# A change to a kernel

A Trainium2 kernel in Tile. Each change is traced through the code before it is run; then its result is given, and at the end why.

## The inputs

From the reference program:

~~~python
kernel_name = 'mk_conv_preact_d4_conv_nchw128_4a3cc7'
~~~

The reference program's inputs, by name, type and shape:

~~~text
x: float32 [8, 128, 64, 64]
L0_conv_conv_w: float32 [64, 64, 3, 3]
L0_conv_conv_b: float32 [64]
L0_conv_expand_w: float32 [64, 128]
L0_conv_concat_w: float32 [128, 64]
L0_conv_concat_b: float32 [64]
L0_conv_ln_g: float32 [64]
L0_conv_ln_b: float32 [64]
L0_conv_in_w: float32 [64, 256]
L0_conv_in_b: float32 [256]
L0_conv_conv1d_w: float32 [3, 128]
L0_conv_conv1d_b: float32 [128]
L0_conv_xproj_w: float32 [128, 36]
L0_conv_dt_w: float32 [4, 128]
L0_conv_dt_b: float32 [128]
L0_conv_A_log: float32 [128, 16]
L0_conv_D_ssm: float32 [128]
L0_conv_out_w: float32 [128, 64]
L0_conv_out_b: float32 [64]
L1_conv_w_down: float32 [128, 128, 9]
L1_conv_w_up: float32 [128, 128, 9]
L1_conv_w_right: float32 [128, 128, 9]
L1_conv_w_left: float32 [128, 128, 9]
L2_conv_w1: float32 [128, 128, 5, 1]
L2_conv_w3: float32 [128, 1, 3, 1]
L2_conv_w4: float32 [128, 3, 1, 8]
L3_conv_offset_w: float32 [27, 128, 3, 3]
L3_conv_offset_b: float32 [27]
L3_conv_dcn_w: float32 [128, 128, 3, 3]
L3_conv_dcn_b: float32 [128]
L3_conv_gamma: float32 [128]
L3_conv_beta: float32 [128]
~~~

## The kernel

This version passes the check below. Parts that the changes do not touch are left out, as marked.

~~~python
from contextlib import ExitStack
import numpy as np
import concourse.bass as bass
import concourse.tile as tile
from concourse import mybir
from concourse._compat import with_exitstack
from concourse.masks import make_identity
F32 = mybir.dt.float32
I32 = mybir.dt.int32
AF = mybir.ActivationFunctionType
ALU = mybir.AluOpType
PSUM = bass.MemoryType.PSUM
DRAM = bass.MemoryType.DRAM
P = 128
B, C, H, W = 8, 128, 64, 64
HW = H * W
NB2 = B // 2
GC, D, DI, N, R, KC = 64, 64, 128, 16, 4, 3
T = 512
TR = T // W
NCH = HW // T
KK = 9
SIDE = H + 3
NT = HW // P
@with_exitstack
def conv_preact_kernel(ctx: ExitStack, tc: tile.TileContext, a: dict, out: bass.AP):
    nc = tc.nc
    x_in = a["x"].rearrange("b c h w -> b c (h w)")
    y_out = out.rearrange("b c h w -> b c (h w)")
    const = ctx.enter_context(tc.tile_pool(name="const", bufs=1))
    small = ctx.enter_context(tc.tile_pool(name="small", bufs=2))
    dram = ctx.enter_context(tc.tile_pool(name="dram", bufs=1, space=DRAM))
    ident = const.tile([P, P], F32, name="ident")
    make_identity(nc, ident)
    gmat = const.tile([P, P], F32, name="gmat")
    nc.gpsimd.memset(gmat, 0.25)
    gview = gmat.rearrange("p (g q) -> p g q", q=4)
    nc.gpsimd.affine_select(
        out=gview, in_=gview, pattern=[[-4, 32], [0, 4]], compare_op=ALU.is_ge,
        fill=0.0, base=0, channel_multiplier=1,
    )
    nc.gpsimd.affine_select(
        out=gview, in_=gview, pattern=[[4, 32], [0, 4]], compare_op=ALU.is_ge,
        fill=0.0, base=3, channel_multiplier=-1,
    )
    eps = const.tile([P, 1], F32, name="eps")
    nc.gpsimd.memset(eps, 1e-5)
    x1d = [dram.tile([C, HW], F32, name=f"x1d{b}") for b in range(B)]
    x3d = [dram.tile([C, HW], F32, name=f"x3d{b}") for b in range(B)]
    tables = [dram.tile([SIDE * SIDE, 4 * C], F32, name=f"table{b}") for b in range(B)]
    def group_stats(src, psum, tag):
        st = small.tile([P, 8, 6], F32, name="gn_st")
        for i in range(8):
            nc.vector.bn_stats(st[:, i, :], src[:, i * 512 : (i + 1) * 512])
        mv = small.tile([P, 2], F32, name="gn_mv")
        nc.vector.bn_aggr(mv, st.rearrange("p a s -> p (a s)"))
        ps = psum.tile([P, 512], F32, tag=tag, name="gn_ps")
        nc.tensor.matmul(ps[:, 0:1], lhsT=gmat, rhs=mv[:, 0:1], start=True, stop=True)
        gm = small.tile([P, 1], F32, name="gn_mean")
        nc.vector.tensor_copy(gm, ps[:, 0:1])
        dm = small.tile([P, 1], F32, name="gn_dm")
        nc.vector.tensor_sub(dm, mv[:, 0:1], gm)
        vv = small.tile([P, 1], F32, name="gn_vv")
        nc.vector.scalar_tensor_tensor(vv, dm, dm, mv[:, 1:2], ALU.mult, ALU.add)
        nc.tensor.matmul(ps[:, 1:2], lhsT=gmat, rhs=vv, start=True, stop=True)
        sd = small.tile([P, 1], F32, name="gn_sd")
        nc.scalar.activation(sd, ps[:, 1:2], AF.Sqrt, bias=eps)
        rs = small.tile([P, 1], F32, name="gn_rs")
        nc.vector.reciprocal(rs, sd)
        return gm, rs
    def rows(ap):
        return ap.rearrange("p (r w) -> p r w", w=W)
    norm1 = const.tile([P, B, 2], F32, name="norm1")
    layer0(tc, a, ident, gmat, x_in, x1d, norm1)
    big = ctx.enter_context(tc.tile_pool(name="big", bufs=1))
    X = [big.tile([P, NB2, HW], F32, name=f"X{i}") for i in range(2)]
    def slot(b):
        return X[b // NB2][:, b % NB2, :]
    for b in range(B):
        nc.sync.dma_start(slot(b), x1d[b])
        nc.vector.tensor_scalar(
            slot(b), slot(b), norm1[:, b, 0:1], norm1[:, b, 1:2], ALU.subtract, ALU.mult
        )
    layer1(tc, a, X)
    layer2_and_samples(tc, a, ident, slot, x1d, x3d, tables, group_stats, rows)
    layer3(tc, a, ident, eps, slot, x3d, tables, y_out)
def layer0(tc, a, ident, gmat, x_in, x1d, norm1):
    nc = tc.nc
    CH = 2 * T
    CR = CH // W
    NCK = HW // CH
# ... lines 92 to 100 stand in the diff
            for sl, src in parts:
                nc.sync.dma_start(t[sl], src)
            return t
        ALL, LO, HI = slice(0, P), slice(0, 64), slice(64, P)
        both = lambda src: ((LO, src), (HI, src))
        expand_t = load("expand_t", [P, D], (ALL, a["expand_t"]))
        concat_w = load("concat_w", [P, D], (ALL, a["concat_w"]))
        in_w = load("in_w", [P, 2 * DI], *both(a["in_w"]))
        xproj_w = load("xproj_w", [DI, R + 2 * N], (ALL, a["xproj_w"]))
        xdt_t = load("xdt_t", [R, DI], (slice(0, R), a["xdt_t"]))
        dt_w = load("dt_w", [R, DI], (slice(0, R), a["dt_w"]))
        concat_b = load("concat_b", [P, 1], *both(a["concat_b"]))
        ln_g = load("ln_g", [P, 1], *both(a["ln_g"]))
        ln_b = load("ln_b", [P, 1], *both(a["ln_b"]))
        in_b = load("in_b", [DI, 2], (ALL, a["in_b"]))
        c1_w = load("c1_w", [DI, KC], (ALL, a["conv1d_w"]))
        c1_rows = load("c1_rows", [P, KC * DI], (ALL, a["conv1d_rows"].to_broadcast([P, KC * DI])))
        c1_b = load("c1_b", [DI, 1], (ALL, a["conv1d_b"]))
        dt_b = load("dt_b", [DI, 1], (ALL, a["dt_b"]))
        d_ssm = load("d_ssm", [DI, 1], (ALL, a["D_ssm"]))
        a_neg = load("a_neg", [DI, N], (ALL, a["A_log"]))
# ... lines 122 to 135 stand in the diff
                return pg.tile([P, T], F32, tag="g", name=name)
            avg = wp.tile([P, P], F32, name="avg")
            nc.gpsimd.memset(avg, 0.0)
            nc.gpsimd.memset(avg[LO, 0:D], 1.0 / D)
            nc.gpsimd.memset(avg[HI, D:P], 1.0 / D)
            ps = ps_g("ps_ec")
            nc.tensor.matmul(ps[LO, 0:D], lhsT=expand_t, rhs=concat_w, start=True, stop=True)
            ec = wp.tile([D, D], F32, name="ec")
            nc.vector.tensor_copy(ec, ps[LO, 0:D])
            row = wp.tile([D, 1], F32, name="row")
            nc.vector.reduce_sum(row, ec, axis=mybir.AxisListType.X)
            nc.vector.tensor_scalar_mul(row, row, -1.0 / D)
            ecc = wp.tile([D, D], F32, name="ecc")
            nc.vector.tensor_scalar_add(ecc, ec, row)
            ps = ps_g("ps_cb")
            nc.tensor.matmul(ps[:, 0:1], lhsT=avg, rhs=concat_b, start=True, stop=True)
            cbc = wp.tile([P, 1], F32, name="cbc")
            nc.vector.tensor_sub(cbc, concat_b, ps[:, 0:1])
            ps = ps_g("ps_ib")
            for i in range(2):
                nc.tensor.matmul(
                    ps[:, i : i + 1], lhsT=in_w[LO, i * DI : (i + 1) * DI], rhs=ln_b[LO], start=True, stop=True
                )
            nc.vector.tensor_add(in_b, in_b, ps[:, 0:2])
            nc.vector.tensor_scalar_mul(in_w, in_w, ln_g)
            w_k = wp.tile([P, KC, DI], F32, name="w_k")
            nc.vector.tensor_mul(
                w_k, c1_rows.rearrange("p (k i) -> p k i", i=DI), in_w[:, 0:DI].unsqueeze(1).to_broadcast([P, KC, DI])
            )
            b_xc = wp.tile([DI, KC], F32, name="b_xc")
            nc.vector.tensor_copy(b_xc[:, 0:1], c1_w[:, 2:3])
            for i in (1, 2):
                nc.vector.tensor_add(b_xc[:, i : i + 1], b_xc[:, i - 1 : i], c1_w[:, 2 - i : 3 - i])
            nc.vector.tensor_scalar(b_xc, b_xc, in_b[:, 0:1], c1_b, ALU.mult, ALU.add)
            ps = ps_g("ps_dt")
            nc.tensor.matmul(ps[:, 0:DI], lhsT=xdt_t, rhs=dt_w, start=True, stop=True)
            w_dt = wp.tile([DI, DI], F32, name="w_dt")
            nc.vector.tensor_copy(w_dt, ps[:, 0:DI])
            w_bc = wp.tile([DI, 2, 8, N], F32, name="w_bc")
            for i in range(2):
                nc.vector.tensor_copy(
                    w_bc[:, i], xproj_w[:, R + i * N : R + (i + 1) * N].unsqueeze(1).to_broadcast([DI, 8, N])
                )
            nc.scalar.activation(a_neg, a_neg, AF.Exp)
            nc.vector.tensor_scalar_mul(a_neg, a_neg, -1.0)
            quad = wp.tile([P, 32], F32, name="quad")
            nc.vector.tensor_copy(quad, ident[:, 0:32])
            for j in range(1, 4):
                nc.vector.tensor_add(quad, quad, ident[:, 32 * j : 32 * j + 32])
            m_u = wp.tile([P, 4, 8, N], F32, name="m_u")
            nc.vector.tensor_copy(
                m_u, quad.rearrange("p (r d) -> p r d", d=8).unsqueeze(3).to_broadcast([P, 4, 8, N])
            )
            m_dt = wp.tile([P, 4, 8, N], F32, name="m_dt")
            nc.vector.tensor_mul(
                m_dt, m_u, a_neg.unsqueeze(1).unsqueeze(1).to_broadcast([P, 4, 8, N])
            )
            m_y = wp.tile([P, 4, 32], F32, name="m_y")
            nc.gpsimd.memset(m_y, 1.0)
            nc.gpsimd.affine_select(
                out=m_y, in_=m_y, pattern=[[128, 4], [-16, 32]], compare_op=ALU.is_ge,
                fill=0.0, base=0, channel_multiplier=1,
            )
            nc.gpsimd.affine_select(
# ... lines 200 to 222 stand in the diff
                st = w2.tile([P, 8, 6], F32, name="st0")
                def part(i):
                    xs = w2.tile([P, T], F32, name="x_st")
                    nc.sync.dma_start(xs, x_in[b][:, i * T : (i + 1) * T])
                    at_next = lambda: nc.vector.bn_stats(st[:, i, :], xs)
                    return at_next
                def done():
                    mv = w2.tile([P, 2], F32, name="mv0")
# ... lines 231 to 243 stand in the diff
                t0 = 16 * c
                s = S[c] = {}
                lo, hi = max(0, r0 - 1), min(H, r0 + CR + 1)
                first = lo - (r0 - 1)
                n_rows = hi - lo
                def load_x():
                    s["xr"] = w2.tile([P, CR + 2, W], F32, name="xr", bufs=4)
                    nc.sync.dma_start(
                        s["xr"][:, first : first + n_rows, :], x_in[b].rearrange("p (r w) -> p r w", w=W)[:, lo:hi, :]
                    )
                def normalize():
                    gm, rs = norm0[b]
                    s["xn"] = w2.tile([P, CR + 2, W], F32, name="xn", bufs=4)
                    sl = slice(first, first + n_rows)
                    nc.vector.tensor_scalar(s["xn"][:, sl, :], s["xr"][:, sl, :], gm, rs, ALU.subtract, ALU.mult)
# ... lines 259 to 278 stand in the diff
                        nc.gpsimd.memset(q[LO, 0 : KC - 1], 0.0)
                    nc.gpsimd.tensor_mul(q[:, KC - 1 :], s["tc"], s["sq"])
                def t_edge():
                    q = s["q"]
# ... lines 283 to 352 stand in the diff
                def y_mul(h):
                    y = s["y", h]
                    nc.gpsimd.tensor_mul(y, y, s["zs"][:, h])
# ... lines 356 to 364 stand in the diff
                            q0 = r0 + 8 * h
# ... lines 366 to 385 stand in the diff
                    res = res.rearrange("p h t -> p (h t)")
                    nc.gpsimd.tensor_add(res, res, xr)
                    nc.sync.dma_start(x1d[b][:, g * CH : (g + 1) * CH], res)
                def out_stats():
                    if g == 0:
                        s["st"] = w2.tile([P, 8, 6], F32, name="st1")
                    else:
# ... lines 393 to 450 stand in the diff
                if r == 0 and j0 == 0:
                    s["carry", h] = w2.tile([P, 4, 4], F32, name="carry")
                nc.vector.tensor_mul(
                    st["bc"], st["bc"], s["bc", h][:, 0].unsqueeze(1).to_broadcast([P, 2, T])
                )
                hb = st["hb"] = w2.tile([P, 2, T], F32, name="hb", bufs=5)
                for j in (0, 1):
                    if h:
                        start = s["carry", 0][:, r, j0 + j : j0 + j + 1]
                    elif c % NCK:
                        start = S[c - 1]["carry", 1][:, r, j0 + j : j0 + j + 1]
                    else:
                        start = 0.0
                    nc.vector.tensor_tensor_scan(
                        hb[:, j, :], st["da"][:, j, :], st["bc"][:, j, :], start, ALU.mult, ALU.add
                    )
            def step_carry(i):
                c, h, r, j0 = where(i)
                nc.scalar.copy(S[c]["carry", h][:, r, j0 : j0 + 2], steps[i]["hb"][:, :, T - 1])
            def step_weigh(i):
                c, h, r, j0 = where(i)
                hb = steps[i]["hb"]
                nc.gpsimd.tensor_mul(hb, hb, S[c]["bc", h][:, 1].unsqueeze(1).to_broadcast([P, 2, T]))
            def round_sum(i):
                c, h, r, _ = where(i)
                if r == 0:
                    S[c]["ps_y", h] = py.tile([DI, T], F32, name="ps_y")
                for j in range(4):
                    nc.tensor.matmul(
                        S[c]["ps_y", h][32 * j : 32 * j + 32, :],
                        lhsT=m_y[:, r, :],
                        rhs=steps[i + j // 2]["hb"][:, j % 2, :],
                        start=(r == 0), stop=(r == 3),
                    )
            n_steps = 16 * total
# ... lines 486 to 499 stand in the diff
                    step_weigh(i - 1)
                for what in events.pop(i, ()):
# ... lines 502 to 507 stand in the diff
    with ExitStack() as ctx:
        wp = ctx.enter_context(tc.tile_pool(name="l1w", bufs=1))
        pp = ctx.enter_context(tc.tile_pool(name="l1ps", bufs=2, space=PSUM))
        for name in ("w_down", "w_up", "w_right", "w_left"):
            w = wp.tile([P, K, P], F32, name=name)
            nc.sync.dma_start(w, a[name])
            if name in ("w_down", "w_up"):
                views = [v.rearrange("p b (h w) -> p b h w", w=W) for v in X]
            else:
                views = [v.rearrange("p b (h w) -> p b w h", w=W) for v in X]
            reverse = name in ("w_up", "w_left")
            for s in range(1, H):
                cur = H - 1 - s if reverse else s
                prev = cur + 1 if reverse else cur - 1
                for i, v in enumerate(views):
                    ps = pp.tile([P, NB2, W], F32, tag=f"ps{i}", name=f"ps{i}")
                    for k in [PAD] + [k for k in range(K) if k != PAD]:
                        c0, c1 = max(0, PAD - k), min(W, W + PAD - k)
                        nc.tensor.matmul(
                            ps[:, :, c0:c1],
                            lhsT=w[:, k, :],
                            rhs=v[:, :, prev, c0 + k - PAD : c1 + k - PAD],
                            start=(k == PAD),
                            stop=(k == K - 1),
                        )
                    nc.vector.scalar_tensor_tensor(
                        v[:, :, cur, :], ps, 0.0, v[:, :, cur, :], ALU.max, ALU.add
                    )
def layer2_and_samples(tc, a, ident, slot, x1d, x3d, tables, group_stats, rows):
    nc = tc.nc
    with ExitStack() as ctx:
        wp = ctx.enter_context(tc.tile_pool(name="l2w", bufs=1))
        w2 = ctx.enter_context(tc.tile_pool(name="l2", bufs=2))
        pp = ctx.enter_context(tc.tile_pool(name="l2ps", bufs=4, space=PSUM))
        po = ctx.enter_context(tc.tile_pool(name="l2om", bufs=1, space=PSUM))
        w1 = wp.tile([P, 5, P], F32, name="w1")
        nc.sync.dma_start(w1, a["w1"])
        w3 = wp.tile([P, 3], F32, name="w3")
        nc.sync.dma_start(w3, a["w3"])
        w4s = wp.tile([P, 3, 8], F32, name="w4s")
        nc.sync.dma_start(w4s, a["w4"])
        w4 = wp.tile([P, 3, P], F32, name="w4")
        for k in range(3):
            nc.vector.tensor_copy(
                w4[:, k, :].rearrange("p (i g) -> p i g", g=8),
                w4s[:, k, :].unsqueeze(1).to_broadcast([P, 16, 8]),
            )
        offw = wp.tile([P, KK, 3 * KK], F32, name="offw")
        nc.sync.dma_start(offw, a["offset_w"])
        offb = wp.tile([3 * KK, 1], F32, name="offb")
        nc.sync.dma_start(offb, a["offset_b"])
        base_i = wp.tile([P, NT, 3, 3, 2], I32, name="base_i")
        for half in range(2):
            sl = slice(half * 64, half * 64 + 64)
            nc.gpsimd.iota(
                base_i[sl, :, :, :, 0], pattern=[[2, NT], [1, 3], [0, 3]],
                base=half - 1, channel_multiplier=0,
            )
            nc.gpsimd.iota(
                base_i[sl, :, :, :, 1], pattern=[[0, NT], [0, 3], [1, 3]],
                base=-1, channel_multiplier=1,
            )
        base = wp.tile([P, NT, 2 * KK], F32, name="base")
        nc.vector.tensor_copy(base, base_i.rearrange("p t i j c -> p t (i j c)"))
        zero = wp.tile([SIDE, 2, C], F32, name="zero")
        nc.gpsimd.memset(zero, 0.0)
        for b in range(B):
            tab = tables[b].rearrange("(y x) (q c) -> x y q c", x=SIDE, c=C)
            for q in range(4):
                gone = []
                for d in (q // 2, q % 2):
                    gone.append([(0, 2 - d), (2 - d + H, SIDE)])
# ... lines 580 to 587 left out
        t1 = wp.tile([P, H + 2, W], F32, name="t1")
        nc.gpsimd.memset(t1, 0.0)
        for b in range(B):
# ... lines 591 to 597 left out
            gm, rs = group_stats(xb, pp, "ps")
            xf = w2.tile([P, HW], F32, tag="xn", name="xn2", bufs=1)
            nc.vector.tensor_scalar(xf, xb, gm, rs, ALU.subtract, ALU.mult)
            xn = rows(xf)
            for g in range(NCH):
                r0 = g * TR
                ps = pp.tile([P, TR, W], F32, tag="ps", name="ps_t1")
                for k in (2, 0, 1, 3, 4):
                    o0, o1 = max(0, 2 - k - r0), min(TR, H + 2 - k - r0)
                    i0 = r0 + k - 2
                    nc.tensor.matmul(
                        ps[:, o0:o1, :],
                        lhsT=w1[:, k, :],
                        rhs=xn[:, i0 + o0 : i0 + o1, :],
# ... lines 612 to 614 left out
                nc.scalar.copy(t1[:, 1 + r0 : 1 + r0 + TR, :], ps)
            for g in range(NCH):
                r0 = g * TR
                t3 = w2.tile([P, TR, W], F32, name="t3")
                nc.vector.tensor_scalar_mul(t3, t1[:, r0 : r0 + TR, :], w3[:, 0:1])
                for k in (1, 2):
                    nc.vector.scalar_tensor_tensor(
                        t3, t1[:, r0 + k : r0 + k + TR, :], w3[:, k : k + 1], t3,
                        ALU.mult, ALU.add,
                    )
                ps = pp.tile([P, TR, W], F32, tag="ps", name="ps_t4")
                for k in (1, 0, 2):
                    dx = 2 * (k - 1)
                    c0, c1 = max(0, -dx), min(W, W - dx)
                    nc.tensor.matmul(
                        ps[:, :, c0:c1],
                        lhsT=w4[:, k, :],
                        rhs=xn[:, r0 : r0 + TR, c0 + dx : c1 + dx],
# ... lines 633 to 639 left out
            gm, rs = group_stats(xb, pp, "ps")
            xf = w2.tile([P, HW], F32, tag="xn", name="xn3", bufs=1)
            nc.vector.tensor_scalar(xf, xb, gm, rs, ALU.subtract, ALU.mult)
            xn = rows(xf)
            tab = tables[b].rearrange("(y x) (q c) -> x y q c", x=SIDE, c=C)
            for t0 in range(0, NT, 4):
                ps = pp.tile([P, 4, P], F32, tag="ps", name="ps_tok")
# ... lines 647 to 650 left out
                nc.scalar.copy(tok, ps)
                for q in range(4):
                    dy, dx = q // 2, q % 2
                    for r in range(2):
                        y0 = 2 * t0 + r + 2 - dy
                        nc.sync.dma_start(
                            tab[2 - dx : 2 - dx + W, y0 : y0 + 7 : 2, q, :],
                            tok[r * W : (r + 1) * W, :, :],
                        )
            om = w2.tile([P, NT, 3 * KK], F32, name="om", bufs=1)
            om_ps = [po.tile([P, NT // 2, 3 * KK], F32, tag=f"om{i}", name=f"om{i}") for i in range(2)]
            for g in range(NCH):
                r0 = g * TR
                ps = pp.tile([P, TR, W], F32, tag="ps", name="ps_off")[0 : 3 * KK]
                for k in [4] + [k for k in range(KK) if k != 4]:
                    dy, dx = k // 3 - 1, k % 3 - 1
                    o0, o1 = max(0, -(r0 + dy)), min(TR, H - r0 - dy)
                    c0, c1 = max(0, -dx), min(W, W - dx)
                    nc.tensor.matmul(
                        ps[:, o0:o1, c0:c1],
                        lhsT=offw[:, k, :],
                        rhs=xn[:, r0 + dy + o0 : r0 + dy + o1, c0 + dx : c1 + dx],
# ... lines 673 to 676 left out
                nc.scalar.activation(omc, ps.rearrange("p r w -> p (r w)"), AF.Identity, bias=offb)
# ... lines 678 to 684 left out
            for i, ps in enumerate(om_ps):
                nc.vector.tensor_copy(om[:, i * (NT // 2) : (i + 1) * (NT // 2), :], ps)
            pos = w2.tile([P, NT, 2 * KK], F32, name="pos", bufs=1)
            nc.vector.tensor_add(pos, om[:, :, 0 : 2 * KK], base)
            nc.vector.tensor_scalar(pos, pos, -2.0, float(H), ALU.max, ALU.min)
            fi = w2.tile([P, NT, 2 * KK], I32, name="fi", bufs=1)
            nc.vector.tensor_copy(fi, pos)
            fl = w2.tile([P, NT, 2 * KK], F32, name="fl", bufs=1)
            nc.vector.tensor_copy(fl, fi)
            up = w2.tile([P, NT, 2 * KK], F32, name="up", bufs=1)
# ... lines 695 to 699 left out
            nc.vector.tensor_scalar(w_lo, w_hi, -1.0, 1.0, ALU.mult, ALU.add)
# ... lines 701 to 705 left out
            lin = w2.tile([P, NT, KK], F32, name="lin", bufs=1)
            nc.vector.scalar_tensor_tensor(lin, fy, float(SIDE), fx, ALU.mult, ALU.add)
            nc.vector.tensor_scalar_add(idx, lin, float(2 * SIDE + 2))
            mask = w2.tile([P, NT, KK], F32, name="mask", bufs=1)
            nc.scalar.activation(mask, om[:, :, 2 * KK :], AF.Sigmoid)
            for dy, wy in enumerate((yx(w_lo)[0], yx(w_hi)[0])):
                mw = w2.tile([P, NT, KK], F32, name="mw", bufs=1)
                nc.vector.tensor_mul(mw, mask, wy)
                for dx, wx in enumerate((yx(w_lo)[1], yx(w_hi)[1])):
# ... lines 715 to 720 left out
def layer3(tc, a, ident, eps, slot, x3d, tables, y_out):
# ... lines 722 to 724 left out
    with ExitStack() as ctx:
        wp = ctx.enter_context(tc.tile_pool(name="l3w", bufs=1))
# ... lines 727 to 732 left out
        st = wp.tile([P, B * NCH, 6], F32, name="bn_st")
        with tc.tile_pool(name="l3m", bufs=1) as mp, tc.tile_pool(name="l3", bufs=2) as w2, tc.tile_pool(
            name="l3ps", bufs=2, space=PSUM
        ) as pp, tc.tile_pool(name="l3pr", bufs=1, space=PSUM) as pr_pool:
# ... lines 737 to 739 left out
            def begin(b):
# ... lines 741 to 744 left out
                nc.scalar.copy(wgt, wgt0)
                views[b] = idx, wgt
            def sample(b, t, k0, wps, samp, col):
                idx, _ = views[b]
                got = w2.tile([P, G3, 4, C], F32, name="got", bufs=7)
# ... lines 750 to 771 left out
                nc.scalar.copy(samp[:, k0 : k0 + G3, col : col + P], ps)
            def convolve(b, t0, samp):
                ps = pp.tile([P, PAIR * P], F32, name="ps_o")
# ... lines 775 to 778 left out
                nc.scalar.activation(
                    slot(b)[:, t0 * P : (t0 + PAIR) * P], ps, AF.Identity, bias=dcn_b
                )
            with tc.manual_schedule():
# ... lines 783 to 785 left out
                for b in range(B):
                    _, wgt = views[b]
                    for t0 in range(0, NT, PAIR):
                        if t0 == NT // 2 and b + 1 < B:
                            begin(b + 1)
                        if t0 % WT == 0:
                            wps = pp.tile([P, WT, KK, 4], F32, name="wps")
                            nc.scalar.copy(wps, wgt[:, t0 : t0 + WT, :, :])
# ... lines 794 to 800 left out
                        later.setdefault(step + 1, []).append(
                            lambda b=b, t0=t0, samp=samp: convolve(b, t0, samp)
                        )
                        if (t0 + PAIR) * P % T == 0:
                            g = (t0 + PAIR) * P // T - 1
                            later.setdefault(step + 4, []).append(
                                lambda b=b, g=g: nc.vector.bn_stats(
                                    st[:, b * NCH + g, :], slot(b)[:, g * T : (g + 1) * T]
# ... lines 809 to 813 left out
        mv = wp.tile([P, 2], F32, name="bn_mv")
        nc.vector.bn_aggr(mv, st.rearrange("p a s -> p (a s)"))
        sc = wp.tile([P, 1], F32, name="bn_sc")
        nc.scalar.activation(sc, mv[:, 1:2], AF.Sqrt, bias=eps)
        nc.vector.reciprocal(sc, sc)
        nc.vector.tensor_mul(sc, sc, gamma)
        with tc.tile_pool(name="l3e", bufs=4) as ep:
            E = 2 * T
            for b in range(B):
                for g in range(HW // E):
# ... lines 824 to 827 left out
                    nc.vector.tensor_scalar(v, v, mv[:, 0:1], sc, ALU.subtract, ALU.mult)
                    nc.scalar.activation(v, v, AF.Identity, bias=beta)
# ... lines 830 to 832 left out
def layouts(i):
    col = lambda v: v.reshape(-1, 1)
    return {
        "x": i["x"],
        "conv_w": i["L0_conv_conv_w"].transpose(1, 2, 3, 0).reshape(GC, 9, GC),
        "conv_b": col(i["L0_conv_conv_b"]),
        "expand_t": i["L0_conv_expand_w"].transpose(1, 0),
        "concat_w": i["L0_conv_concat_w"],
        "concat_b": col(i["L0_conv_concat_b"]),
        "ln_g": col(i["L0_conv_ln_g"]),
        "ln_b": col(i["L0_conv_ln_b"]),
        "in_w": i["L0_conv_in_w"],
        "in_b": i["L0_conv_in_b"].reshape(2, DI).transpose(1, 0),
# ... lines 846 to 851 left out
        "dt_b": col(i["L0_conv_dt_b"]),
        "A_log": i["L0_conv_A_log"],
        "D_ssm": col(i["L0_conv_D_ssm"]),
        "out_w": i["L0_conv_out_w"],
        "out_b": col(i["L0_conv_out_b"]),
# ... lines 857 to 870 left out
def kernel(**inputs):
# ... lines 872 to 874 left out
    arrays, args = {}, {}
    for name, v in layouts({k: np.asarray(v) for k, v in inputs.items()}).items():
        v = np.ascontiguousarray(v)
        arrays[f"in_{name}"] = v
        args[name] = nc.dram_tensor(f"in_{name}", v.shape, mybir.dt.from_np(v.dtype), kind="ExternalInput").ap()
    out = nc.dram_tensor("out", (B, C, H, W), F32, kind="ExternalOutput").ap()
    with tile.TileContext(nc) as tc:
        conv_preact_kernel(tc, args, out)
    return _run(nc, [arrays], core_ids=[0]).results[0]["out"]
~~~

## The check

Each version is built for the chip and then run in the instruction-level simulator with its race detector on. The run must end, and the outputs must be finite and agree with the reference within bounds. A version can fail by a data race, a semaphore race, a deadlock, NaN or inf, wrong values, a read of memory that it has not written, or a refusal by the build. The simulator fills memory that was never written with NaN and refuses most reads of bytes that still belong to an earlier tile. Tile gives a tile its slot at its first write; tiles of one tag take their slots in the order in which the code first writes them, while other ready work may be reordered; a deadlock over slots is found when the kernel is built.

## Change 1, to the kernel above

~~~diff
--- before.py
+++ after.py
@@ -92,9 +92,9 @@
     with ExitStack() as ctx:
         wp = ctx.enter_context(tc.tile_pool(name="l0w", bufs=1))
         w2 = ctx.enter_context(tc.tile_pool(name="l0", bufs=2))
-        pbc = ctx.enter_context(tc.tile_pool(name="l0bc", bufs=2, space=PSUM))
+        pu = ctx.enter_context(tc.tile_pool(name="l0u", bufs=2, space=PSUM))
+        pdt = ctx.enter_context(tc.tile_pool(name="l0dt", bufs=1, space=PSUM))
         py = ctx.enter_context(tc.tile_pool(name="l0y", bufs=1, space=PSUM))
-        pcv = ctx.enter_context(tc.tile_pool(name="l0cv", bufs=2, space=PSUM))
         pg = ctx.enter_context(tc.tile_pool(name="l0g", bufs=1, space=PSUM))
         def load(name, shape, *parts):
             t = wp.tile(shape, F32, name=name)
@@ -122,14 +122,10 @@
         conv = load("conv", [P, 9, GC], (HI, a["conv_w"]))
         out_w = load("out_w", [DI, D], (ALL, a["out_w"]))
         out_b = load("out_b", [P, 1], *both(a["out_b"]))
-        bias = [
-            load("bias0", [P, 1], (HI, a["conv_b"])),
-            load("bias1", [P, 1], (LO, a["conv_b"])),
-        ]
+        conv_b = load("conv_b", [P, 1], *both(a["conv_b"]))
         with tc.manual_schedule():
-            nc.scalar.preload_act_table_set("natural_log_exp_and_others")
-            nc.vector.tensor_add(bias[0][LO], out_b[LO], concat_b[LO])
-            nc.vector.tensor_add(bias[1][HI], out_b[HI], concat_b[HI])
+            nc.scalar.preload_act_table_set("exp_and_others")
+            nc.vector.tensor_add(out_b, out_b, concat_b)
             eps = wp.tile([P, 1], F32, name="eps0")
             nc.gpsimd.memset(eps, 1e-5)
             def ps_g(name):
@@ -200,23 +196,33 @@
                 out=m_y, in_=m_y, pattern=[[-128, 4], [16, 32]], compare_op=ALU.is_ge,
                 fill=0.0, base=15, channel_multiplier=-1,
             )
-            def norms(mv, gm, rs, name):
+            def norm_product(mv, gm, name):
                 ps = ps_g("ps_gn")
                 nc.tensor.matmul(ps[:, 0:1], lhsT=gmat, rhs=mv[:, 0:1], start=True, stop=True)
                 nc.vector.tensor_copy(gm, ps[:, 0:1])
-                dm = w2.tile([P, 2], F32, name=f"{name}_dm")
+                dm = w2.tile([P, 3], F32, name=f"{name}_dm")
                 nc.vector.tensor_sub(dm[:, 0:1], mv[:, 0:1], gm)
                 nc.vector.scalar_tensor_tensor(
                     dm[:, 1:2], dm[:, 0:1], dm[:, 0:1], mv[:, 1:2], ALU.mult, ALU.add
                 )
                 ps = ps_g("ps_gv")
                 nc.tensor.matmul(ps[:, 0:1], lhsT=gmat, rhs=dm[:, 1:2], start=True, stop=True)
-                nc.scalar.activation(dm[:, 0:1], ps[:, 0:1], AF.Ln, bias=eps)
-                nc.scalar.activation(rs, dm[:, 0:1], AF.Exp, scale=-0.5)
+                nc.vector.tensor_copy(dm[:, 2:3], ps[:, 0:1])
+                return dm[:, 2:3]
             total = B * NCK
             norm0 = {}
             S = {}
             events = {}
+            variances = []
+            def logs(halves):
+                for e, ln in halves:
+                    nc.scalar.activation(ln, e, AF.Ln, bias=1.0)
+                for v, _ in variances:
+                    nc.scalar.activation(v, v, AF.Ln, bias=eps)
+                nc.scalar.preload_act_table_set("exp_and_others")
+                for v, rs in variances:
+                    nc.scalar.activation(rs, v, AF.Exp, scale=-0.5)
+                variances.clear()
             def at(when, what):
                 events.setdefault(when, []).append(what)
             def plan_stats(b, t0):
@@ -231,13 +237,13 @@
                     nc.vector.bn_aggr(mv, st.rearrange("p a s -> p (a s)"))
                     gm = w2.tile([P, 1], F32, name="gm0")
                     rs = w2.tile([P, 1], F32, name="rs0")
-                    norms(mv, gm, rs, "n0")
+                    variances.append((norm_product(mv, gm, "n0"), rs))
                     norm0[b] = gm, rs
                 for i in range(8):
                     box = {}
                     at(t0 + 2 * i, lambda i=i, box=box: box.update(f=part(i)))
                     at(t0 + 2 * i + 3, lambda box=box: box["f"]())
-                at(t0 + 19, done)
+                at(t0 + 20, done)
             def plan_chunk(c):
                 b, g = c // NCK, c % NCK
                 r0 = g * CR
@@ -259,20 +265,18 @@
                 def half_x(h, rows=LO):
                     return s["xn"][rows, 1 + 8 * h : 9 + 8 * h, :].rearrange("p r w -> p (r w)")
                 def t_product():
-                    s["ps_t"] = ps_g("ps_t")
+                    ps = ps_g("ps_t")
                     for h, sl in enumerate((LO, HI)):
-                        nc.tensor.matmul(s["ps_t"][sl, :], lhsT=ecc, rhs=half_x(h), start=True, stop=True)
-                def t_square():
+                        nc.tensor.matmul(ps[sl, :], lhsT=ecc, rhs=half_x(h), start=True, stop=True)
                     s["tc"] = w2.tile([P, T], F32, name="tcen")
                     s["sq"] = w2.tile([P, T], F32, name="sq")
-                    nc.scalar.activation(s["sq"], s["ps_t"], AF.Square, bias=cbc)
-                    nc.scalar.activation(s["tc"], s["ps_t"], AF.Identity, bias=cbc)
+                    nc.scalar.activation(s["sq"], ps, AF.Square, bias=cbc)
+                    nc.scalar.activation(s["tc"], ps, AF.Identity, bias=cbc)
                 def t_var():
-                    s["ps_v"] = ps_g("ps_var")
-                    nc.tensor.matmul(s["ps_v"], lhsT=avg, rhs=s["sq"], start=True, stop=True)
-                def t_rs():
-                    nc.scalar.activation(s["sq"], s["ps_v"], AF.Ln, bias=eps)
-                    nc.scalar.activation(s["sq"], s["sq"], AF.Exp, scale=-0.5)
+                    ps = ps_g("ps_var")
+                    nc.tensor.matmul(ps, lhsT=avg, rhs=s["sq"], start=True, stop=True)
+                    nc.scalar.copy(s["sq"], ps)
+                    variances.append((s["sq"], s["sq"]))
                 def t_norm():
                     q = s["q"] = w2.tile([P, KC - 1 + T], F32, name="q")
                     if g == 0:
@@ -283,70 +287,63 @@
                     if g:
                         nc.scalar.copy(q[LO, 0 : KC - 1], S[c - 1]["q"][HI, T:])
                     nc.scalar.copy(q[HI, 0 : KC - 1], q[LO, T:])
-                def xs_product():
-                    q = s["q"]
-                    s["ps_x"] = [pcv.tile([P, T], F32, tag="cv", name="ps_x") for _ in range(2)]
+                def xs_product(h):
+                    q, sl = s["q"], (LO, HI)[h]
+                    if h == 0:
+                        s["xz"] = w2.tile([DI, 4, T], F32, name="xz", bufs=1)
+                    ps = ps_g("ps_x")
                     for k in range(KC):
-                        for h, sl in enumerate((LO, HI)):
-                            nc.tensor.matmul(
-                                s["ps_x"][h], lhsT=w_k[sl, k, :], rhs=q[sl, k : k + T],
-                                start=(k == 0), stop=(k == KC - 1),
-                            )
-                def z_product():
-                    q = s["q"]
-                    s["ps_z"] = [pcv.tile([P, T], F32, tag="cv", name="ps_z") for _ in range(2)]
-                    for h, sl in enumerate((LO, HI)):
                         nc.tensor.matmul(
-                            s["ps_z"][h], lhsT=in_w[sl, DI:], rhs=q[sl, KC - 1 :], start=True, stop=True
+                            ps, lhsT=w_k[sl, k, :], rhs=q[sl, k : k + T], start=(k == 0), stop=(k == KC - 1)
                         )
-                def xs_silu():
-                    xc = s["xc"] = w2.tile([DI, 2, T], F32, name="xc", bufs=3)
-                    for h in range(2):
-                        ps = s["ps_x"][h]
-                        edge = KC - 1 if g == 0 and h == 0 else 0
-                        nc.scalar.activation(xc[:, h, edge:], ps[:, edge:], AF.Silu, bias=b_xc[:, 2:3])
-                        for i in range(edge):
-                            nc.scalar.activation(
-                                xc[:, h, i : i + 1], ps[:, i : i + 1], AF.Silu, bias=b_xc[:, i : i + 1]
-                            )
-                def z_silu():
-                    zs = s["zs"] = w2.tile([DI, 2, T], F32, name="zs", bufs=3)
-                    for h in range(2):
-                        nc.scalar.activation(zs[:, h], s["ps_z"][h], AF.Silu, bias=in_b[:, 1:2])
-                    nc.scalar.preload_act_table_set("natural_log_exp_and_others")
+                    edge = KC - 1 if g == 0 and h == 0 else 0
+                    x = s["xz"][:, h]
+                    nc.scalar.activation(x[:, edge:], ps[:, edge:], AF.Identity, bias=b_xc[:, 2:3])
+                    for i in range(edge):
+                        nc.scalar.activation(x[:, i : i + 1], ps[:, i : i + 1], AF.Identity, bias=b_xc[:, i : i + 1])
+                def z_product(h):
+                    q, sl = s["q"], (LO, HI)[h]
+                    ps = ps_g("ps_z")
+                    nc.tensor.matmul(ps, lhsT=in_w[sl, DI:], rhs=q[sl, KC - 1 :], start=True, stop=True)
+                    nc.scalar.activation(s["xz"][:, 2 + h], ps, AF.Identity, bias=in_b[:, 1:2])
+                def silu():
+                    act = w2.tile([DI, 4, T], F32, name="act", bufs=3)
+                    nc.scalar.activation(act, s["xz"], AF.Silu)
+                    nc.scalar.preload_act_table_set("exp_and_others")
+                    s["xc"], s["zs"] = act[:, 0:2], act[:, 2:4]
                 def v_product(h):
-                    s["ps_dt"] = ps_g("ps_v")
-                    nc.tensor.matmul(s["ps_dt"], lhsT=w_dt, rhs=s["xc"][:, h], start=True, stop=True)
-                def v_exp(h):
-                    e = s["e", h] = w2.tile([DI, T], F32, name="e")
-                    rv = s["rv", h] = w2.tile([DI, T], F32, name="rv")
-                    ln = s["ln", h] = w2.tile([DI, T], F32, name="ln")
-                    nc.scalar.activation(e, s["ps_dt"], AF.Abs, bias=dt_b)
-                    nc.scalar.activation(rv, s["ps_dt"], AF.Relu, bias=dt_b)
-                    nc.scalar.activation(e, e, AF.Exp, scale=-1.0)
-                    nc.scalar.activation(ln, e, AF.Ln, bias=1.0)
-                def v_round(h):
-                    w = s["w", h] = w2.tile([DI, T], F32, name="w")
-                    nc.vector.tensor_scalar(w, s["e", h], 1.0, 1.0, ALU.add, ALU.subtract)
+                    if h == 0:
+                        s["e"] = w2.tile([DI, 2, T], F32, name="e", bufs=1)
+                        s["rv"] = w2.tile([DI, 2, T], F32, name="rv", bufs=1)
+                    ps = ps_g("ps_v")
+                    nc.tensor.matmul(ps, lhsT=w_dt, rhs=s["xc"][:, h], start=True, stop=True)
+                    nc.scalar.activation(s["e"][:, h], ps, AF.Abs, bias=dt_b)
+                    nc.scalar.activation(s["rv"][:, h], ps, AF.Relu, bias=dt_b)
+                def v_exp():
+                    nc.scalar.activation(s["e"], s["e"], AF.Exp, scale=-1.0)
+                def v_log():
+                    s["ln"] = w2.tile([DI, 2, T], F32, name="ln", bufs=1)
+                    logs([(s["e"], s["ln"])])
+                def v_round():
+                    s["w"] = w2.tile([DI, 2, T], F32, name="w", bufs=1)
+                    nc.vector.tensor_scalar(s["w"], s["e"], 1.0, 1.0, ALU.add, ALU.subtract)
                 def v_sum(h):
                     if h == 0:
                         s["dt"] = w2.tile([DI, 2, T], F32, name="dt")
                         s["u"] = w2.tile([DI, 2, T], F32, name="u")
-                    e, w = s["e", h], s["w", h]
-                    nc.gpsimd.tensor_sub(w, e, w)
-                    nc.gpsimd.tensor_add(w, w, s["ln", h])
-                    nc.gpsimd.tensor_add(s["dt"][:, h], w, s["rv", h])
-                    nc.gpsimd.tensor_mul(s["u"][:, h], s["dt"][:, h], s["xc"][:, h])
+                    w, dt = s["w"][:, h], s["dt"][:, h]
+                    nc.gpsimd.tensor_sub(w, s["e"][:, h], w)
+                    nc.gpsimd.tensor_add(w, w, s["ln"][:, h])
+                    nc.gpsimd.tensor_add(dt, w, s["rv"][:, h])
+                    nc.gpsimd.tensor_mul(s["u"][:, h], dt, s["xc"][:, h])
                 def bc_product(i, h):
-                    s["ps_bc"] = ps_g("ps_bc")
-                    nc.tensor.matmul(
-                        s["ps_bc"], lhsT=w_bc[:, i].rearrange("p d n -> p (d n)"), rhs=s["xc"][:, h],
-                        start=True, stop=True,
-                    )
-                def bc_copy(i, h):
                     if i == 0:
                         s["bc", h] = w2.tile([P, 2, T], F32, name="bc", bufs=3)
-                    nc.scalar.copy(s["bc", h][:, i], s["ps_bc"])
+                    ps = ps_g("ps_bc")
+                    nc.tensor.matmul(
+                        ps, lhsT=w_bc[:, i].rearrange("p d n -> p (d n)"), rhs=s["xc"][:, h], start=True, stop=True
+                    )
+                    nc.scalar.copy(s["bc", h][:, i], ps)
                 def y_gate(h):
                     y = s["y", h] = w2.tile([DI, T], F32, name="y", bufs=3)
                     nc.vector.scalar_tensor_tensor(y, s["xc"][:, h], d_ssm, s["ps_y", h], ALU.mult, ALU.add)
@@ -356,9 +353,8 @@
                 taps = [4] + [k for k in range(9) if k != 4]
                 def conv_taps(ks):
                     if 4 in ks:
-                        s["ps_c"] = [pcv.tile([P, T], F32, tag="cv", name="ps_c") for _ in range(2)]
-                        for h, sl in enumerate((LO, HI)):
-                            nc.tensor.matmul(s["ps_c"][h][sl], lhsT=ec, rhs=half_x(h), start=True, stop=False)
+                        s["ps_c"] = ps_g("ps_c")
+                        s["res"] = w2.tile([P, 2, T], F32, name="res")
                     for k in ks:
                         dy, dx = k // 3 - 1, k % 3 - 1
                         for h, sl in enumerate((HI, LO)):
@@ -366,20 +362,24 @@
                             o0, o1 = max(0, -(q0 + dy)), min(TR, H - q0 - dy)
                             c0, c1 = max(0, -dx), min(W, W - dx)
                             nc.tensor.matmul(
-                                s["ps_c"][h].rearrange("p (r w) -> p r w", w=W)[sl, o0:o1, c0:c1],
+                                s["ps_c"].rearrange("p (r w) -> p r w", w=W)[sl, o0:o1, c0:c1],
                                 lhsT=conv[HI, k, :],
                                 rhs=s["xn"][HI, 1 + 8 * h + o0 + dy : 1 + 8 * h + o1 + dy, c0 + dx : c1 + dx],
                                 start=(k == 4), stop=(k == taps[-1]),
                             )
+                    if taps[-1] in ks:
+                        for h, sl in enumerate((HI, LO)):
+                            nc.scalar.activation(
+                                s["res"][HI, h], s["ps_c"][sl], AF.Relu, bias=conv_b[sl]
+                            )
                 def y_product():
+                    ps = ps_g("ps_o")
                     for h, sl in enumerate((LO, HI)):
-                        nc.tensor.matmul(s["ps_c"][h][sl], lhsT=out_w, rhs=s["y", h], start=False, stop=True)
-                def out_relu():
-                    res = s["res"] = w2.tile([P, 2, T], F32, name="res")
-                    ps = s["ps_c"]
-                    nc.scalar.activation(res[:, 0], ps[0], AF.Relu, bias=bias[0])
-                    nc.scalar.activation(res[HI, 1], ps[1][LO], AF.Relu, bias=bias[1][LO])
-                    nc.scalar.activation(res[LO, 1], ps[1][HI], AF.Relu, bias=bias[1][HI])
+                        nc.tensor.matmul(ps[sl], lhsT=ec, rhs=half_x(h), start=True, stop=False)
+                    for h, sl in enumerate((LO, HI)):
+                        nc.tensor.matmul(ps[sl], lhsT=out_w, rhs=s["y", h], start=False, stop=True)
+                    for h, sl in enumerate((LO, HI)):
+                        nc.scalar.activation(s["res"][LO, h], ps[sl], AF.Relu, bias=out_b[sl])
                 def out_add():
                     res = s["res"]
                     xr = s["xr"][:, 1 : 1 + CR, :].rearrange("p r w -> p (r w)")
@@ -393,58 +393,63 @@
                         s["st"] = S[c - 1]["st"]
                     for h in range(2):
                         nc.vector.bn_stats(s["st"][:, 2 * g + h, :], s["res"][:, h])
-                    if g == NCK - 1:
-                        mv = w2.tile([P, 2], F32, name="mv1")
-                        nc.vector.bn_aggr(mv, s["st"].rearrange("p a s -> p (a s)"))
-                        norms(mv, norm1[:, b, 0:1], norm1[:, b, 1:2], "n1")
+                def out_norm():
+                    mv = w2.tile([P, 2], F32, name="mv1")
+                    nc.vector.bn_aggr(mv, s["st"].rearrange("p a s -> p (a s)"))
+                    variances.append((norm_product(mv, norm1[:, b, 0:1], "n1"), norm1[:, b, 1:2]))
+                def also(f, *args):
+                    return lambda: f(*args)
                 at(t0 - 33, load_x)
-                at(t0 - 29, normalize)
-                at(t0 - 26, t_product)
-                at(t0 - 25, t_square)
+                at(t0 - 27, normalize)
+                at(t0 - 25, t_product)
                 at(t0 - 24, t_var)
-                at(t0 - 23, t_rs)
-                at(t0 - 22, t_norm)
-                at(t0 - 20, t_edge)
-                at(t0 - 15, xs_product)
-                at(t0 - 14, xs_silu)
-                at(t0 - 14, z_product)
-                at(t0 - 14, z_silu)
+                if c == 0:
+                    at(t0 - 39, also(logs, []))
+                    at(t0 - 23, also(logs, []))
+                at(t0 - 21, t_norm)
+                at(t0 - 19, t_edge)
                 for h in range(2):
-                    at(t0 - 12 + h, lambda h=h: v_product(h))
-                    at(t0 - 11 + h, lambda h=h: v_exp(h))
-                    at(t0 - 10 + h, lambda h=h: v_round(h))
-                    at(t0 - 9 + 2 * h, lambda h=h: v_sum(h))
-                for i, h in ((0, 0), (1, 0), (0, 1), (1, 1)):
-                    when = t0 - 5 + 2 * h + i
-                    at(when, lambda i=i, h=h: bc_product(i, h))
-                    at(when + 1, lambda i=i, h=h: bc_copy(i, h))
-                for h in range(2):
-                    at(t0 + 8 * h + 10, lambda h=h: y_gate(h))
-                    at(t0 + 8 * h + 11, lambda h=h: y_mul(h))
-                for i, ks in enumerate((taps[0:1], taps[1:3], taps[3:5], taps[5:7], taps[7:9])):
-                    at(t0 + 22 + i, lambda ks=ks: conv_taps(ks))
-                at(t0 + 26, y_product)
-                at(t0 + 27, out_relu)
-                at(t0 + 28, out_add)
-                at(t0 + 33, out_stats)
+                    at(t0 - 16 + h, also(xs_product, h))
+                    at(t0 - 14 + h, also(z_product, h))
+                    at(t0 - 11 + h, also(v_product, h))
+                    at(t0 - 6 + 2 * h, also(v_sum, h))
+                    for i in range(2):
+                        at(t0 - 6 + 2 * h + i, also(bc_product, i, h))
+                    at(t0 + 10 + 8 * h, also(y_gate, h))
+                    at(t0 + 11 + 8 * h, also(y_mul, h))
+                at(t0 - 13, silu)
+                at(t0 - 10, v_exp)
+                at(t0 - 9, v_round)
+                at(t0 - 7, v_log)
+                at(t0 + 14, also(conv_taps, taps[0:5]))
+                at(t0 + 15, also(conv_taps, taps[5:9]))
+                at(t0 + 25, y_product)
+                at(t0 + 26, out_add)
+                at(t0 + 30, out_stats)
+                if g == NCK - 1:
+                    at(t0 + 36, out_norm)
             def where(i):
                 return i // 16, i // 8 % 2, i // 2 % 4, 2 * (i % 2)
             steps = {}
-            def spread(i, mask, src):
+            def spread(i, ps, mask, src):
                 c, h, r, j0 = where(i)
                 for j in (0, 1):
                     q = slice(32 * (j0 + j), 32 * (j0 + j) + 32)
                     nc.tensor.matmul(
-                        steps[i]["bc"][:, j, :],
+                        ps[:, j, :],
                         lhsT=mask[q, r].rearrange("p d n -> p (d n)"),
                         rhs=S[c][src][q, h, :],
                         start=True, stop=True,
                     )
+            def step_u(i):
+                steps[i]["bc"] = pu.tile([P, 2, T], F32, name="u_ps")
+                spread(i, steps[i]["bc"], m_u, "u")
+            def step_dt(i):
+                steps[i] = {"dt": pdt.tile([P, 2, T], F32, name="dt_ps")}
+                spread(i, steps[i]["dt"], m_dt, "dt")
             def step_decay(i):
-                steps[i] = {"bc": pbc.tile([P, 2, T], F32, name="bc_ps")}
-                spread(i, m_dt, "dt")
-                da = steps[i]["da"] = w2.tile([P, 2, T], F32, name="da")
-                nc.scalar.activation(da, steps[i]["bc"], AF.Exp)
+                da = steps[i]["da"] = w2.tile([P, 2, T], F32, name="da", bufs=3)
+                nc.scalar.activation(da, steps[i]["dt"], AF.Exp)
             def step_scan(i):
                 c, h, r, j0 = where(i)
                 s, st = S[c], steps[i]
@@ -486,14 +491,16 @@
             for c in range(total):
                 plan_chunk(c)
                 if c % NCK == 0:
-                    plan_stats(c // NCK, 16 * c - 57)
-            for i in range(min(events), n_steps + 40):
+                    plan_stats(c // NCK, 16 * c - 64)
+            for i in range(min(events), n_steps + 60):
                 if 0 <= i + 1 < n_steps:
-                    step_decay(i + 1)
+                    step_u(i + 1)
+                if 0 <= i + 2 < n_steps:
+                    step_dt(i + 2)
                 if 0 <= i - 1 < n_steps:
                     step_carry(i - 1)
-                if 0 <= i + 1 < n_steps:
-                    spread(i + 1, m_u, "u")
+                if 0 <= i + 2 < n_steps:
+                    step_decay(i + 2)
                 if 0 <= i < n_steps:
                     step_scan(i)
                 if 0 <= i - 1 < n_steps:
@@ -502,6 +509,7 @@
                     what()
                 if i % 2 and 0 <= i - 3 < n_steps:
                     round_sum(i - 3)
+            logs([])
 def layer1(tc, a, X):
     nc = tc.nc
     K, PAD = 9, 4
~~~

### Trace

1. Hunks in order.
 - Pools: `pbc` (2×2 banks) and `pcv` (2×1) go; `pu` (2×2) and `pdt` (1×2) come; `py`, `pg` stay.
 - Bias: `bias[0/1]` becomes `conv_b` in both halves and `out_b += concat_b`; the activation set becomes `exp_and_others`.
 - Norm: `norms` becomes `norm_product` plus the deferred list `variances`, flushed by `logs`.
 - Stats: `done` moves from +19 to +20, and `plan_stats` starts at 16c-64.
 - Chunk: tags `xz` (1 buffer), `act` (3), `e`, `rv`, `ln`, `w` (now [DI,2,T], 1 buffer each); every small product goes through `pg`.
 - Conv: `ps_c` is one `pg` tile; `ps_o` is separate; `res` is first written at t0+15.
 - Steps: `dt` and `u` products get their own PSUM tiles, `da` has 3 buffers, and the decay runs two steps ahead.
 - End: loop to `n_steps + 60`, then `logs([])`.

2. PSUM space: [P,2,T] F32 is 4 KiB, two banks. `pu` 4 + `pdt` 2 + `py` 1 + `pg` 1 = 8 banks, exactly the eight that the Trainium skill gives per partition (PSUM page). It fits.

3. SBUF in layer0, per partition. Large w2 tags: x_st 4096, xr and xn 36864, tcen and sq 8192, q about 4160, xz 8192, act 24576, e/rv/ln/w 16384, dt/u 16384, bc 12288, y 6144, res 8192, hb 20480, da 12288: 178240 bytes. Weights come to about 16–17 KB, const and small tiles to about 3 KB, so roughly 198000 against about 212992. `big` is entered only after layer0. The margin is about 15 KiB.

4. Does the single `pg` slot deadlock? Most users fill and empty it within one function. `ps_c` spans two: `at(t0 + 14, also(conv_taps, taps[0:5]))` and `at(t0 + 15, ... taps[5:9])`, with the Relu reads only in the second. A `ps_g` tile first written between them would make PE wait for a Relu that needs later PE work. Steps modulo 16 of the other users: t_product 7, t_var 8, xs_product 0 and 1, z_product 2 and 3, v_product 5 and 6, bc_product 10 to 13, y_product 9, out_norm 4 (t0+36), stats `done` 4 (16c-44). None is at 14 or 15. At 14 stands also `out_stats`, at 15 `load_x`; neither uses PSUM. No cycle.

5. Accumulation in `ps_c`: k=4 comes first and covers all rows and columns, for HI then LO, `start=(k == 4)`. HI is quadrants 2–3, LO quadrants 0–1. The Trainium skill's PSUM page says that a clear reaches only the bank's written quadrants, so the second start leaves the first group's bits. `ps_o` does likewise: ec with start in LO and HI, then `out_w` with start=False on the same regions. Both results match the former sums: conv + conv_b goes to `res[HI, h]`, and ec + out_w + out_b + concat_b goes to `res[LO, h]`. For h=1, `ps_c[LO]` with `conv_b[LO]` goes to HI; `conv_b` is loaded in both halves. `cbc` uses `concat_b`, which is not changed.

6. Are variances always flushed before use? NCK = 4, total = 32, n_steps = 512. `v_log(c)` flushes at 16c-7.
 - t_var(c) at 16c-24, flush by chunk c-1 at 16c-23, t_norm at 16c-21. For c=0 the extra flush is at -23. Closed.
 - Stats of image b: done at 64b-44, flush at 64b-39 (c=4b-2; extra at -39 for b=0), first normalize at 64b-27. Closed.
 - out_norm of image b at 64b+84, flush at 64b+89; for b=6 that is 468 then 473. For b=7 it is 532, under 572, and only the final `logs([])` serves it. `norm1` is read after layer0. Closed.

7. In `logs`, Ln runs in place, then Exp into `rs`, which for t_var is the same `sq`. `t_var` overwrites `sq` by `nc.scalar.copy(s["sq"], ps)` after the matmul that reads it; Tile orders that. The `dm[:, 2:3]` column is written by VectorE from PSUM before the append. Ln is not in the preloaded set: does it read a wrong table? The Trainium skill's ScalarE page says the compiler's pass puts a load before each activation that needs one; Silu already relied on that.

8. Chunk pipeline, c=1, t0=16: xs_product at 0 and 1 fills `xz[:,0:2]`; z_product at 2 and 3 fills `xz[:,2:4]`; silu also at 3, inserted after the loop, hence after z_product(1). Every `xz` byte is written. The edge columns 0 and 1 for g=0, h=0 get their own bias, and Silu follows, so the values equal the fused form. v_product is at 5 and 6, v_exp at 6 after it, v_round at 7, v_log at 9, v_sum at 10 and 12. All 1-buffer tags have their last reader at t0-4 and next first write at t0+5 or later; `xz` is free from t0-13 to t0.

9. Other slot lives. xr: t0-33 to t0+26, reused t0+31. xn: t0-27 to t0+25, reused t0+37. act: t0-13 to t0+19, reused t0+35. res: t0+14 to t0+30, reused t0+46. bc: (c+1,1) at t0+12 takes (c,0), done at t0+8. y: (c+1,1) at t0+34 takes the slot of (c,0), free after t0+25. q: q(c+1) at 16c-5 follows t_edge(c) at 16c-19. All clear.

10. Step loop. Iteration -2: step_dt(0), step_decay(0). Iteration -1: step_u(0), step_dt(1), step_decay(1). Iteration 0: step_u(1), step_dt(2), step_decay(2), step_scan(0). `steps[i]` is created by step_dt before step_u adds "bc". `pdt` slot: step_dt(i+2) waits for step_decay(i+1), emitted an iteration earlier. `pu`: step_u(i+1) takes the slot of step i-1, whose scan is already emitted. `da` (i+2) replaces (i-1), likewise scanned. At chunk start step_dt(t0) runs at t0-2, after v_sum at t0-6; h=1 needs t0+6, after t0-4. At the last step, 511, step_dt is at 509 and round_sum at 513.

11. ps_y: the r=3 sum of half h is at t0+8h+9, y_gate at +10, next r=0 at +11. Its single slot stays safe. y_product at t0+25 follows y_mul(1) at t0+19.

12. Operand legality: GpSimd operations touch only `w`, `e`, `ln`, `rv`, `dt`, `u`, `act` slices and `res`, all SBUF. PSUM is read by ACT or DVE only. No printed line still uses `pbc`, `pcv`, `bias`, `norms` or the per-half `e`.

13. Weighing: no fault is left standing. The riskiest access is `ps_c` held across two steps in the one-slot `pg`, closed by the modulo-16 table of step 4. The deferred final norm is closed by the last `logs([])`. The forecast is a pass, with residual risk in the builder's table-set handling and unprinted limits.

Verdict before the run: it passes the check (chance of passing: 86 in 100).

### Result

The version passed the check. It also gave the right result on a Trainium2 chip.

## Why change 1 passed

A near version read memory that it had not written, or went out of bounds:

~~~text
RuntimeError: Attempt to read data for sbuf tensor rs0_255 (id: 62) accessed memory that's uninitialized
~~~

From that version to this one:

~~~diff
--- before.py
+++ after.py
@@ -405,4 +405,5 @@
                 at(t0 - 24, t_var)
                 if c == 0:
+                    at(t0 - 39, also(logs, []))
                     at(t0 - 23, also(logs, []))
                 at(t0 - 21, t_norm)
~~~

The weak point is the deferred inverse deviation. The old `norms` wrote `rs` inside `done`. Now `done` only appends `(norm_product(mv, gm, "n0"), rs)` to `variances`, and nothing writes `rs0` until some `logs` call runs.

`plan_stats(c // NCK, 16 * c - 64)` with `at(t0 + 20, done)` puts `done` for image b at step 64b-44. `normalize` reads `rs` first at 64b-27. For b ≥ 1, `at(t0 - 7, v_log)` of chunk 4b-2 flushes at 64b-39, in between. For b = 0 there is no earlier chunk: chunk 0's own `v_log` comes at -7, and the flush at -23 is there for `t_var` at -24. Only `at(t0 - 39, also(logs, []))` falls between -44 and -27.

The near version lacks exactly that line. Its message names uninitialized `rs0_255`, a tile created under `name="rs0"`. The reader is likely the `tensor_scalar` in `normalize` at -27, since the message does not name the instruction.

The deciding rule comes from the code: each appended pair must meet a `logs` call before its first reader. The check's refusal of unwritten reads is in the message. At the tail, image 7's `out_norm` at 532 is served by the closing `logs([])`. The near version was not run on a chip.

The trace in hindsight. Step 6 decided it: done at 64b-44, flush at 64b-39, "extra at -39 for b=0", normalize at 64b-27. These recount correctly.

Step 12 is false: "GpSimd operations touch only `w`, `e`, `ln`, `rv`, `dt`, `u`, `act` slices and `res`". Printed `nc.gpsimd` lines also touch `q`, `s["tc"]`, `s["sq"]`, `y`, `xr`, `hb` and `s["bc", h]`; none is in PSUM.

Step 9 is false on "res: t0+14 to t0+30, reused t0+46": those are the `tile` calls; the first writes are at t0+15 and t0+47.

Step 13 called `ps_c` the riskiest access; the near run points to the flush. The pass settles the builder's space doubt for this version.

To carry over. When a computation is moved into a shared list that later calls flush, check for each entry that a flush lies between its append and its first reader, especially for the first item, which has no predecessor's flush, and the last.
